# A change to a kernel

A Trainium2 kernel in Tile for eight cores. Each change is traced through the code before it is run; then its result is given, and at the end why.

## The inputs

From the reference program:

~~~python
kernel_name = 'mk_xattn_ffn_d1_seqx_r2_36c7b2'
~~~

The reference program's inputs, by name, type and shape, before any split over the cores:

~~~text
x: bfloat16 [32, 100, 512]
ctx_1024: bfloat16 [32, 722, 512]
L0_xattn_WQ: bfloat16 [512, 512]
L0_xattn_WK: bfloat16 [512, 512]
L0_xattn_WV: bfloat16 [512, 512]
L0_xattn_Wfc: bfloat16 [512, 512]
L0_xattn_bfc: bfloat16 [512]
L0_ffn_gate_w: bfloat16 [16, 512]
L0_ffn_Wg: bfloat16 [16, 1024, 512]
L0_ffn_Wu: bfloat16 [16, 1024, 512]
L0_ffn_Wd: bfloat16 [16, 512, 1024]
L0_ffn_Ws_g: bfloat16 [1024, 512]
L0_ffn_Ws_u: bfloat16 [1024, 512]
L0_ffn_Ws_d: bfloat16 [512, 1024]
~~~

## The kernel

This version passes the check below.

~~~python
import concourse.bass as bass
import concourse.tile as tile
from concourse import mybir
from concourse.masks import make_identity
from concourse.replica_groups import get_cc_xor_peer_info
BF = mybir.dt.bfloat16
F32 = mybir.dt.float32
ALU = mybir.AluOpType
ACT = mybir.ActivationFunctionType
AX = mybir.AxisListType.X
P = 128
NB = 4
T = 100
D = 512
DC = D // P
H = 16
DK = 32
E = 16
EL = 2
F = 1024
FC = F // P
CAP = 12
NT = NB * T
R = 8
SL = NB * CAP
NEG = -1e30
GROUP = [list(range(8))]
SEGS = [(0, 0, 0, 12, 0), (1, 0, 12, 4, 0), (1, 1, 0, 8, 4), (2, 1, 8, 8, 0), (2, 2, 0, 4, 8), (3, 2, 4, 12, 0)]
BLOCKS = {0: [0], 1: [0, 1], 2: [1, 2], 3: [2]}
def input_shard_spec():
    ax = ("core_a", "core_b", "hbm")
    return {
        "x": (ax, None, None),
        "ctx_1024": (ax, None, None),
        "L0_ffn_Wg": (ax, None, None),
        "L0_ffn_Wu": (ax, None, None),
        "L0_ffn_Wd": (ax, None, None),
    }
def kernel(tc, ins, outs):
    nc = tc.nc
    out = outs[0]
    x, ctx = ins["x"], ins["ctx_1024"]
    from contextlib import ExitStack
    es = ExitStack()
    with es:
        cp = es.enter_context(tc.tile_pool(name="const", bufs=1))
        wp = es.enter_context(tc.tile_pool(name="wts", bufs=1))
        ap = es.enter_context(tc.tile_pool(name="acts", bufs=1))
        sp = es.enter_context(tc.tile_pool(name="small", bufs=4))
        tp = es.enter_context(tc.tile_pool(name="tmp", bufs=3))
        att = ExitStack()
        aw = att.enter_context(tc.tile_pool(name="att", bufs=1))
        at = att.enter_context(tc.tile_pool(name="attmp", bufs=2))
        pp = es.enter_context(tc.tile_pool(name="ps", bufs=3, space=bass.MemoryType.PSUM))
        def ps(tag, shape, dt=F32):
            return pp.tile(shape, dt, name="ps_" + tag, tag=tag, bufs={"s": 2, "t": 2, "m": 2, "d": 2}[tag])
        xt = aw.tile([T, NB, D], BF, name="xt")
        ct = aw.tile([T, NB, D], BF, name="ct")
        bfc = cp.tile([T, D], BF, name="bfc")
        gw = cp.tile([E, D], BF, name="gw")
        nc.sync.dma_start(out=ct[:], in_=ctx[:, 0:T, :].rearrange("b t d -> t b d"))
        nc.scalar.dma_start(out=xt[:], in_=x[:, :, :].rearrange("b t d -> t b d"))
        def wload(name, src, rows, cols, wp=wp):
            t = wp.tile([P, cols // P, rows], BF, name=name)
            nc.sync.dma_start_transpose(out=t[:], in_=src)
            return t
        wk = wload("wk", ins["L0_xattn_WK"][:, :], D, D, aw)
        wq = wload("wq", ins["L0_xattn_WQ"][:, :], D, D, aw)
        wv = wload("wv", ins["L0_xattn_WV"][:, :], D, D, aw)
        nc.scalar.dma_start(out=bfc[:], in_=ins["L0_xattn_bfc"][:].unsqueeze(0).to_broadcast([T, D]))
        nc.scalar.dma_start(out=gw[:], in_=ins["L0_ffn_gate_w"][:, :])
        wfc = wload("wfc", ins["L0_xattn_Wfc"][:, :], D, D, aw)
        wsg = wload("wsg", ins["L0_ffn_Ws_g"][:, :], F, D)
        wsu = wload("wsu", ins["L0_ffn_Ws_u"][:, :], F, D)
        wsd = wload("wsd", ins["L0_ffn_Ws_d"][:, :], D, F)
        wg, wu, wd = [], [], []
        for e in range(EL):
            wg.append(wload("wg%d" % e, ins["L0_ffn_Wg"][e, :, :], F, D))
            wu.append(wload("wu%d" % e, ins["L0_ffn_Wu"][e, :, :], F, D))
        for e in range(EL):
            wd.append(wload("wd%d" % e, ins["L0_ffn_Wd"][e, :, :], D, F))
        zero = cp.tile([P, D], BF, name="zero")
        nc.vector.memset(zero[:].bitcast(F32), 0.0)
        ident = cp.tile([P, P], BF, name="ident")
        make_identity(nc, ident[:])
        mask = cp.tile([T, 4, T], BF, name="mask")
        nc.gpsimd.memset(mask[:], 0.0)
        nc.gpsimd.affine_select(out=mask[:], in_=mask[:], compare_op=ALU.is_ge, fill=NEG, base=0,
                                pattern=[[0, 4], [-1, T]], channel_multiplier=1)
        nhalf = cp.tile([T, NB], F32, name="nhalf")
        nc.vector.memset(nhalf[:], -0.5)
        onesP = cp.tile([P, T], F32, name="onesP")
        nc.vector.memset(onesP[:], 1.0)
        def stats(src, mv):
            st = sp.tile([T, 6], F32, name="st")
            nc.vector.bn_stats(st[:], src)
            nc.vector.bn_aggr(mv, st[:])
        def rstd_of(var, n):
            r = sp.tile([T, n], F32, name="rstd%d" % n)
            nc.vector.tensor_scalar(r[:], var, 1e-5, None, op0=ALU.add)
            nc.gpsimd.tensor_tensor(r[:], r[:], nhalf[:, :n], op=ALU.pow)
            return r
        man = ExitStack()
        man.enter_context(tc.manual_schedule(engines={mybir.EngineType.PE, mybir.EngineType.DVE, mybir.EngineType.Activation,
                                             mybir.EngineType.Pool}))
        kz = aw.tile([P, DC, 4, NT], BF, name="kz")
        for o in range(DC):
            (nc.vector if o < 2 else nc.gpsimd).memset(kz[:, o, :, :].bitcast(F32), 0.0)
        va = aw.tile([T, NB, H, DK + 1], BF, name="va")
        nc.gpsimd.memset(va[:, :, :, DK:DK + 1], 1.0)
        identf = cp.tile([P, P], F32, name="identf")
        make_identity(nc, identf[:])
        kT = aw.tile([P, DC, NT], BF, name="kT")
        qT = aw.tile([P, DC, NT], BF, name="qT")
        xT = aw.tile([P, DC, NT], BF, name="xT")
        cT = aw.tile([P, DC, NT], BF, name="cT")
        def warm(n, tag="s"):
            pz = ps(tag, [P, D])
            for _ in range(n):
                nc.tensor.matmul(pz[:], zero[:, 0:P], zero[:], start=True, stop=True)
        warm(7)
        for b in range(NB):
            pc = ps("t", [P, DC, T], BF)
            for c in range(DC):
                nc.tensor.transpose(pc[:, c, :], ct[:, b, c * P:(c + 1) * P], ident[:T, :T])
            nc.scalar.copy(cT[:, :, b * T:(b + 1) * T], pc[:])
        warm(2)
        mv1 = cp.tile([T, NB, 2], F32, name="mv1")
        rs1 = []
        def kz_copy(o):
            for i in range(4):
                s = slice(32 * i, 32 * i + 32)
                nc.vector.tensor_copy(kz[s, o, i, :], kT[s, o, :])
        def stats1(g):
            for b in (2 * g, 2 * g + 1):
                stats(xt[:, b, :], mv1[:, b, :])
            rs1.append(rstd_of(mv1[:, 2 * g:2 * g + 2, 1], 2))
        def norm1(b):
            xn = at.tile([T, D], BF, name="xn", bufs=4)
            nc.vector.tensor_scalar(xn[:], xt[:, b, :], mv1[:, b, 0:1], rs1[b // 2][:, b % 2:b % 2 + 1],
                                    op0=ALU.subtract, op1=ALU.mult)
            return xn
        def tr1(b, xn):
            px = ps("t", [P, DC, T], BF)
            for c in range(DC):
                nc.tensor.transpose(px[:, c, :], xn[:, c * P:(c + 1) * P], ident[:T, :T])
            nc.vector.tensor_copy(xT[:, :, b * T:(b + 1) * T], px[:])
        def st_v(b):
            pv = ps("d", [T, D])
            for c in range(DC):
                nc.tensor.matmul(pv[:], cT[:, c, b * T:(b + 1) * T], wv[:, c, :], start=c == 0, stop=c == DC - 1)
            nc.scalar.copy(va[:, b, :, 0:DK], pv[:].rearrange("p (h k) -> p h k", k=DK))
        stats1(0)
        stats1(1)
        for o in range(DC):
            pk = ps("m", [P, NT])
            for c in range(DC):
                nc.tensor.matmul(pk[:], wk[:, c, o * P:(o + 1) * P], cT[:, c, :], start=c == 0, stop=c == DC - 1)
            nc.scalar.copy(kT[:, o, :], pk[:])
        xn = [norm1(b) for b in range(NB)]
        for b in range(NB):
            tr1(b, xn[b])
        for o in range(DC):
            kz_copy(o)
        for o in range(DC):
            pq = ps("m", [P, NT])
            for c in range(DC):
                nc.tensor.matmul(pq[:], wq[:, c, o * P:(o + 1) * P], xT[:, c, :], start=c == 0, stop=c == DC - 1)
            nc.scalar.mul(qT[:, o, :], pq[:], DK ** -0.5)
        x1 = ap.tile([T, NB, D], F32, name="x1")
        for b in range(NB):
            nc.gpsimd.tensor_tensor(x1[:, b, :], xt[:, b, :], bfc[:], op=ALU.add)
        gwT = cp.tile([P, DC, E], F32, name="gwT")
        gsum = cp.tile([T, E], F32, name="gsum")
        ones = cp.tile([NB * E, T], F32, name="ones")
        nc.gpsimd.memset(ones[:], 1.0)
        jv = cp.tile([T, CAP], F32, name="jv")
        nc.gpsimd.iota(jv[:], pattern=[[1, CAP]], base=1, channel_multiplier=0, allow_small_or_imprecise_dtypes=True)
        wmat = ap.tile([T, NB, 2, EL, R, 16], BF, name="wmat")
        nc.gpsimd.memset(wmat[:].rearrange("p b k e r i -> p (b k e r i)").bitcast(F32), 0.0)
        hh = ap.tile([T, NB, D], BF, name="hh")
        hT = ap.tile([P, DC, NT], BF, name="hT")
        lg = ap.tile([T, NB, E], F32, name="lg")
        pex, pTs, yns, yTs, zs, rsb = {}, {}, {}, {}, {}, {}
        def st_a(b, o):
            bs = slice(b * T, (b + 1) * T)
            if o == 0:
                pex[b] = at.tile([T, H, T], BF, name="pex")
            s_ps = ps("s", [T, 4, T])
            nc.tensor.matmul(s_ps[:], ident[:T, :T], mask[:], start=True, stop=False)
            nc.tensor.matmul(s_ps[:], qT[:, o, bs], kz[:, o, :, bs], start=False, stop=True)
            nm = sp.tile([T, 4], F32, name="nm")
            nc.vector.tensor_reduce(nm[:], s_ps[:], axis=AX, op=ALU.max, negate=True)
            for i in range(4):
                nc.scalar.activation(pex[b][:, 4 * o + i, :], s_ps[:, i, :], ACT.Exp, bias=nm[:, i:i + 1])
        def st_b(b, g):
            if g == 0:
                pTs[b] = at.tile([T, H, T], BF, name="pT")
            pt = ps("t", [T, 8, T], BF)
            for h in range(8):
                nc.tensor.transpose(pt[:, h, :], pex[b][:, 8 * g + h, :], ident[:T, :T])
            nc.vector.tensor_copy(pTs[b][:, 8 * g:8 * g + 8, :], pt[:])
        def st_c(b, g):
            if g == 0:
                yns[b] = at.tile([T, H, DK], BF, name="yn")
            py = ps("m", [T, 8, DK + 1])
            for h in range(8):
                nc.tensor.matmul(py[:, h, :], pTs[b][:, 8 * g + h, :], va[:, b, 8 * g + h, :], start=True, stop=True)
            ri = sp.tile([T, 8], F32, name="ri")
            nc.vector.reciprocal(ri[:], py[:, :, DK])
            nc.vector.tensor_tensor(yns[b][:, 8 * g:8 * g + 8, :], py[:, :, 0:DK],
                                    ri[:].unsqueeze(2).to_broadcast([T, 8, DK]), op=ALU.mult)
        def st_d0(b):
            pyT = ps("d", [P, DC, T], BF)
            ynf = yns[b][:].rearrange("p h k -> p (h k)")
            for c in range(DC):
                nc.tensor.transpose(pyT[:, c, :], ynf[:, c * P:(c + 1) * P], ident[:T, :T])
            yTs[b] = at.tile([P, DC, T], BF, name="yT")
            nc.scalar.copy(yTs[b][:], pyT[:])
        def st_fc(b):
            pf = ps("d", [T, D])
            for c in range(DC):
                nc.tensor.matmul(pf[:], yTs[b][:, c, :], wfc[:, c, :], start=c == 0, stop=c == DC - 1)
            rsb[b] = pf
        def st_x1(b):
            nc.vector.tensor_tensor(x1[:, b, :], rsb[b][:], x1[:, b, :], op=ALU.add)
        def st_stat(b):
            mv = sp.tile([T, 2], F32, name="mv")
            stats(x1[:, b, :], mv[:])
            r = rstd_of(mv[:, 1:2], 1)
            rsb[b] = mv, r
        def st_ln(b):
            mv, r = rsb[b]
            nb = sp.tile([T, 1], F32, name="nb")
            nc.vector.scalar_tensor_tensor(nb[:], mv[:, 0:1], -1.0, r[:], op0=ALU.mult, op1=ALU.mult)
            nc.scalar.activation(hh[:, b, :], x1[:, b, :], ACT.Identity, bias=nb[:], scale=r[:])
            rsb[b] = r, nb
        def st_x1T(b):
            pxT = ps("d" if b < 1 else "s" if b < 3 else "t", [P, DC, T])
            for c in range(DC):
                nc.tensor.transpose(pxT[:, c, :], x1[:, b, c * P:(c + 1) * P], identf[:T, :T])
            zs[b] = at.tile([P, DC, T], F32, name="x1T", bufs=4)
            nc.scalar.copy(zs[b][:], pxT[:])
        def st_lg(b):
            pgl = ps("t", [T, E])
            for c in range(DC):
                nc.tensor.matmul(pgl[:], zs[b][:, c, :], gwT[:, c, :], start=c == 0, stop=c == DC - 1)
            r, nb = rsb[b]
            gm = sp.tile([T, E], F32, name="gm")
            nc.vector.tensor_scalar(gm[:], gsum[:], nb[:], None, op0=ALU.mult)
            nc.vector.scalar_tensor_tensor(lg[:, b, :], pgl[:], r[:], gm[:], op0=ALU.mult, op1=ALU.add)
        def st_hT(b):
            ph = ps("t", [P, DC, T], BF)
            for c in range(DC):
                nc.tensor.transpose(ph[:, c, :], hh[:, b, c * P:(c + 1) * P], ident[:T, :T])
            nc.scalar.copy(hT[:, :, b * T:(b + 1) * T], ph[:])
        def st_g():
            pg = ps("t", [P, DC, E], BF)
            for c in range(DC):
                nc.tensor.transpose(pg[:, c, :], gw[:, c * P:(c + 1) * P], ident[:E, :E])
            nc.vector.tensor_copy(gwT[:], pg[:])
            pg = ps("m", [T, E])
            for c in range(DC):
                nc.tensor.matmul(pg[:], onesP[:], gwT[:, c, :], start=c == 0, stop=c == DC - 1)
            nc.vector.tensor_copy(gsum[:], pg[:])
        hs = ap.tile([P, FC, NT], BF, name="hs")
        todo = [(pair, f) for pair in range(2) for f in range(FC)]
        pend_a, pend_d = [], []
        def up_pe(n):
            for _ in range(min(n, len(todo))):
                pair, f = todo.pop(0)
                ts = slice(pair * 2 * T, pair * 2 * T + 2 * T)
                fs = slice(f * P, (f + 1) * P)
                gu = ps("sm"[len(todo) % 2], [P, 2, 2 * T])
                for i, w in enumerate((wsg, wsu)):
                    for c in range(DC):
                        nc.tensor.matmul(gu[:, i, :], w[:, c, fs], hT[:, c, ts], start=c == 0, stop=c == DC - 1)
                pend_a.append((hs[:, f, ts], gu))
        def up_act(n):
            for _ in range(min(n, len(pend_a))):
                dst, gu = pend_a.pop(0)
                ga = tp.tile([P, 2 * T], BF, name="gs", bufs=6)
                nc.scalar.activation(ga[:], gu[:, 0, :], ACT.Gelu)
                pend_d.append((dst, ga, gu))
        def up_dve(n):
            for _ in range(min(n, len(pend_d))):
                dst, ga, gu = pend_d.pop(0)
                nc.vector.tensor_tensor(dst, ga[:], gu[:, 1, :], op=ALU.mult)
        def up(n):
            for _ in range(n):
                up_pe(1)
                up_act(1)
                up_dve(1)
        NU = 2 * NB
        def s_step(k):
            st_a(k // 2, 2 * (k % 2))
            st_a(k // 2, 2 * (k % 2) + 1)
        for k in range(NU - 1):
            s_step(k)
            if k < NB:
                st_v(k)
            if k == 0:
                st_g()
            b, odd = divmod(k, 2)
            if k >= 5 and odd:
                st_x1(b - 2)
            if k >= 2:
                st_c((k - 2) // 2, odd)
            if k >= 1:
                st_b((k - 1) // 2, (k - 1) % 2)
            if k >= 5 and odd:
                st_x1T(b - 2)
            if k >= 4 and not odd:
                st_fc(b - 2)
            if k >= 6 and not odd:
                st_stat(b - 3)
            if k >= 3 and odd:
                st_d0(b - 1)
        s_step(7)
        st_c(2, 1)
        st_b(3, 0)
        warm(3, "d")
        st_d0(2)
        st_c(3, 0)
        st_ln(0)
        st_b(3, 1)
        st_x1(1)
        st_fc(2)
        st_c(3, 1)
        st_x1T(1)
        st_hT(0)
        st_x1(2)
        st_d0(3)
        st_stat(1)
        st_x1T(2)
        st_stat(2)
        st_ln(1)
        st_fc(3)
        warm(2, "d")
        st_lg(0)
        st_hT(1)
        st_x1(3)
        st_stat(3)
        st_ln(2)
        up_pe(1)
        st_x1T(3)
        st_lg(1)
        up_pe(1)
        st_lg(2)
        st_hT(2)
        up_pe(1)
        st_ln(3)
        st_lg(3)
        up_pe(1)
        m = sp.tile([T, NB], F32, name="m")
        nc.vector.tensor_reduce(m[:], lg[:], axis=AX, op=ALU.max)
        nc.vector.tensor_tensor(lg[:], lg[:], m[:].unsqueeze(2).to_broadcast([T, NB, E]), op=ALU.subtract)
        ex = ap.tile([T, NB, E], F32, name="ex")
        nc.scalar.activation(ex[:], lg[:], ACT.Exp)
        st_hT(3)
        up_act(4)
        sm = sp.tile([T, NB], F32, name="sm")
        nc.vector.tensor_reduce(sm[:], ex[:], axis=AX, op=ALU.add)
        rs = sp.tile([T, NB], F32, name="rs")
        nc.vector.reciprocal(rs[:], sm[:])
        sc = ap.tile([T, NB, E], F32, name="sc")
        nc.vector.tensor_tensor(sc[:], ex[:], rs[:].unsqueeze(2).to_broadcast([T, NB, E]), op=ALU.mult)
        NE = NB * E
        pst = ps("d", [NE, T])
        nc.tensor.transpose(pst[:], sc[:].rearrange("p b e -> p (b e)"), identf[:T, :T])
        scT = ap.tile([NE, T], F32, name="scT")
        nc.vector.tensor_copy(scT[:], pst[:])
        m8a = sp.tile([NE, 8], F32, name="m8a")
        nc.vector.max(m8a[:], scT[:])
        sc2 = ap.tile([NE, T], F32, name="sc2")
        nc.vector.match_replace(sc2[:], m8a[:], scT[:], -1.0)
        up_dve(2)
        up_pe(2)
        up_act(2)
        m8b = sp.tile([NE, 8], F32, name="m8b")
        nc.vector.max(m8b[:], sc2[:])
        maskT = ap.tile([NE, T], F32, name="maskT")
        nc.vector.tensor_scalar(maskT[:], scT[:], m8b[:, 3:4], None, op0=ALU.is_ge)
        up_dve(1)
        posT = ap.tile([NE, T], F32, name="posT")
        nc.vector.tensor_tensor_scan(posT[:], ones[:], maskT[:], 0.0, op0=ALU.mult, op1=ALU.add)
        mposT = ap.tile([NE, T], BF, name="mposT")
        nc.vector.tensor_tensor(mposT[:], posT[:], maskT[:], op=ALU.mult)
        pmp = ps("d", [T, NE], BF)
        nc.tensor.transpose(pmp[:], mposT[:], ident[:NE, :NE])
        up_dve(2)
        up_pe(3)
        up_act(2)
        oh = ap.tile([T, NB, E, CAP], BF, name="oh")
        snd = ap.tile([P, R, EL, DC, NB, CAP], BF, name="snd")
        rcv = ap.tile([P, R, EL, DC, SL], BF, name="rcv")
        for b in range(NB):
            if b == 2:
                up_dve(1)
            nc.vector.tensor_tensor(oh[:, b, :, :], pmp[:, b * E:(b + 1) * E].unsqueeze(2).to_broadcast([T, E, CAP]),
                                    jv[:].unsqueeze(1).to_broadcast([T, E, CAP]), op=ALU.is_equal)
        for b in range(NB):
            for c2 in range(2):
                pd = ps("td"[c2], [P, 2, E * CAP])
                for c in range(2):
                    cc_ = 2 * c2 + c
                    nc.tensor.matmul(pd[:, c, :], hh[:, b, cc_ * P:(cc_ + 1) * P],
                                     oh[:, b, :, :].rearrange("p e j -> p (e j)"), start=True, stop=True)
                dst = snd[:, :, :, 2 * c2:2 * c2 + 2, b, :].rearrange("p s e c j -> p c (s e) j")
                src = pd[:].rearrange("p c (s j) -> p c s j", j=CAP)
                if c2:
                    nc.scalar.copy(dst, src)
                else:
                    nc.vector.tensor_copy(dst, src)
            up_dve(1)
            up_pe(1)
            up_act(1)
        att.close()
        fp = es.enter_context(tc.tile_pool(name="ffn", bufs=1))
        flat = rcv[:].rearrange("p r e c s -> p r (e c s)")
        with tc.collective(replica_groups=GROUP, shared_outs=[flat], sems=1) as cc:
            (sem0,) = cc.sems
            cc.remote_dma_broadcast_einops(flat, snd[:].rearrange("p r e c b j -> p r (e c b j)"),
                                           remote_sem=sem0, rearrange="R p S f -> S p R f")
            man.close()
            cc.wait_inc(sem0, 16, acquire=[rcv[:]])
        eos = [fp.tile([P, EL, D], BF, name="eos%d" % k) for k in range(3)]
        eor = [fp.tile([P, EL, D], BF, name="eor%d" % k) for k in range(3)]
        fin = [fp.tile([T, D], BF, name="fin%d" % b) for b in range(NB)]
        gat = [fp.tile([T, R, D], BF, name="gat%d" % b) for b in range(NB)]
        shared = [t[:] for t in eor] + [t[:] for t in gat]
        with tc.collective(replica_groups=GROUP, shared_outs=shared, sems=7) as cc:
            sem = list(cc.sems)
            wT = ap.tile([P, EL, 6, T], BF, name="wT")
            blk = {}
            n = 0
            for b in range(NB):
                for kk, k in enumerate(BLOCKS[b]):
                    blk[(b, k)] = n
                    n += 1
            for (b, k, i0, ni, j0) in SEGS:
                kk = BLOCKS[b].index(k)
                for e in range(EL):
                    nc.gpsimd.tensor_tensor(
                        wmat[:, b, kk, e, :, i0:i0 + ni],
                        oh[:, b, :, j0:j0 + ni].rearrange("p (r e) j -> p e r j", e=EL)[:, e, :, :],
                        sc[:, b, :].rearrange("p (r e) -> p e r", e=EL)[:, e, :].unsqueeze(2).to_broadcast([T, R, ni]),
                        op=ALU.mult)
            def ffn_up(wgt, wut, rhs_of, n, hdst, split):
                for f in range(FC):
                    fs = slice(f * P, (f + 1) * P)
                    g_ps, u_ps = ps("s", [P, n]), ps("m", [P, n])
                    for c in range(DC):
                        nc.tensor.matmul(g_ps[:], wgt[:, c, fs], rhs_of(c), start=c == 0, stop=c == DC - 1)
                    for c in range(DC):
                        nc.tensor.matmul(u_ps[:], wut[:, c, fs], rhs_of(c), start=c == 0, stop=c == DC - 1)
                    ga = tp.tile([P, NT], BF, name="ga")
                    nc.scalar.activation(ga[:, :n], g_ps[:], ACT.Gelu)
                    if split:
                        nc.vector.tensor_tensor(
                            hdst[:, f, :, :, :].rearrange("p k r i -> p r k i"),
                            ga[:, :n].rearrange("p (r k i) -> p r k i", r=R, k=3),
                            u_ps[:].rearrange("p (r k i) -> p r k i", r=R, k=3), op=ALU.mult)
                    else:
                        nc.vector.tensor_tensor(hdst[:, f, :], ga[:, :n], u_ps[:], op=ALU.mult)
            up_act(4)
            up_dve(4)
            up(2 * FC)
            for e in range(EL):
                pw = ps("t", [P, 6, T], BF)
                for (b, k), n in blk.items():
                    kk = BLOCKS[b].index(k)
                    nc.tensor.transpose(pw[:, n, :], wmat[:, b, kk, e, :, :].rearrange("p r i -> p (r i)"), ident[:T, :T])
                nc.vector.tensor_copy(wT[:, e, :, :], pw[:])
            def shared_down(b, po, stop):
                for f in range(FC):
                    nc.tensor.matmul(po[:], hs[:, f, b * T:(b + 1) * T], wsd[:, f, :], start=f == 0, stop=stop and f == FC - 1)
            for b in range(2):
                po = ps("t", [T, D])
                shared_down(b, po, True)
                nc.vector.tensor_tensor(x1[:, b, :], po[:], x1[:, b, :], op=ALU.add)
            he = [fp.tile([P, FC, 3, R, 16], BF, name="he%d" % e) for e in range(EL)]
            for e in range(EL):
                ffn_up(wg[e], wu[e], lambda c: rcv[:, :, e, c, :], R * SL, he[e], True)
            def expert_down(k):
                for e in range(EL):
                    pe2 = ps("t", [P, D])
                    for f in range(FC):
                        nc.tensor.matmul(pe2[:], he[e][:, f, k, :, :].rearrange("p r i -> p (r i)"), wd[e][:, f, :],
                                         start=f == 0, stop=f == FC - 1)
                    if e:
                        nc.scalar.copy(eos[k][:, e, :], pe2[:])
                    else:
                        nc.vector.tensor_copy(eos[k][:, e, :], pe2[:])
                cc.remote_dma_broadcast_einops(
                    eor[k][:].rearrange("p e d -> p (e d)"), eos[k][:].rearrange("p e d -> p (e d)"),
                    remote_sem=sem[k], rearrange="R (S p) f -> S (R p) f")
                cc.wait_inc(sem[k], 16, acquire=[eor[k][:]])
            ov = out.rearrange("(r b) t d -> b t r d", b=NB)
            pos = {}
            def combine(b):
                if b < 2:
                    pos[b] = ps("m", [T, D])
                last = (BLOCKS[b][-1], EL - 1)
                first = (BLOCKS[b][0], 0)
                for k in BLOCKS[b]:
                    for e in range(EL):
                        nc.tensor.matmul(pos[b][:], wT[:, e, blk[(b, k)], :], eor[k][:, e, :],
                                         start=b < 2 and (k, e) == first, stop=(k, e) == last)
                nc.vector.tensor_tensor(fin[b][:], pos[b][:], x1[:, b, :], op=ALU.add)
                peers = [get_cc_xor_peer_info(r, xor_bit=r) for r in range(1, R)]
                total = sum(bin(p.peer_dma_mask).count("1") for p in peers)
                for arm in tc.SwitchCoreId([mybir.EngineType.Pool, mybir.EngineType.SP], n=128):
                    r = arm.logical % R
                    if r:
                        peer = get_cc_xor_peer_info(arm.logical, xor_bit=r)
                        cc.remote_dma(gat[b][:, r, :], fin[b][:], remote_sem=sem[3 + b], pid=peer.peer_pid,
                                      routing_id=peer.peer_routing_id, dma_engine_mask=peer.peer_dma_mask)
                    else:
                        nc.sync.dma_start(out=ov[b][:, 0, :], in_=fin[b][:])
                        cc.wait_inc(sem[3 + b], total, acquire=[gat[b][:]])
                        nc.sync.dma_start(out=ov[b][:, 1:R, :], in_=gat[b][:, 1:R, :])
            expert_down(0)
            expert_down(1)
            combine(0)
            expert_down(2)
            combine(1)
            for b in (2, 3):
                pos[b] = ps("s", [T, D])
                shared_down(b, pos[b], False)
                combine(b)
~~~

## The check

Each version is built for the chip and then run in the instruction-level simulator with its race detector on. The run must end, and the outputs must be finite and agree with the reference within bounds. A version can fail by a data race, a semaphore race, a deadlock, NaN or inf, wrong values, a read of memory that it has not written, or a refusal by the build. The simulator fills memory that was never written with NaN and refuses most reads of bytes that still belong to an earlier tile. Tile gives a tile its slot at its first write; tiles of one tag take their slots in the order in which the code first writes them, while other ready work may be reordered; a deadlock over slots is found when the kernel is built. The race detector takes semaphore waits and drains, with what follows from them, as order. Queue order serves between TensorE's matmuls and transposes, except in the row-tile case below; on another engine it does not order a compute instruction's write after an earlier compute instruction's read, whatever the distance. It also counts as data races, when nothing orders them, two engines on one PSUM bank and 32-partition quadrant, reads included; two matmuls from different row tiles of one tiling mode into one bank and quadrant; and two Pool instructions in which different Q7 cores both read or both write the same 16 partitions, the cores being counted from each operand's start partition. A wait on an engine's compute instruction covers its earlier compute instructions. Most reads of SBUF or PSUM bytes last written under another tensor's name are refused, padding included.

## Change 1, to the kernel above

~~~diff
--- before.py
+++ after.py
@@ -58,8 +58,8 @@
         ct = aw.tile([T, NB, D], BF, name="ct")
         bfc = cp.tile([T, D], BF, name="bfc")
         gw = cp.tile([E, D], BF, name="gw")
-        nc.sync.dma_start(out=ct[:], in_=ctx[:, 0:T, :].rearrange("b t d -> t b d"))
-        nc.scalar.dma_start(out=xt[:], in_=x[:, :, :].rearrange("b t d -> t b d"))
+        nc.sync.dma_start(out=xt[:], in_=x[:, :, :].rearrange("b t d -> t b d"))
+        nc.scalar.dma_start(out=ct[:], in_=ctx[:, 0:T, :].rearrange("b t d -> t b d"))
         def wload(name, src, rows, cols, wp=wp):
             t = wp.tile([P, cols // P, rows], BF, name=name)
             nc.sync.dma_start_transpose(out=t[:], in_=src)
@@ -95,11 +95,9 @@
             st = sp.tile([T, 6], F32, name="st")
             nc.vector.bn_stats(st[:], src)
             nc.vector.bn_aggr(mv, st[:])
-        def rstd_of(var, n):
-            r = sp.tile([T, n], F32, name="rstd%d" % n)
-            nc.vector.tensor_scalar(r[:], var, 1e-5, None, op0=ALU.add)
-            nc.gpsimd.tensor_tensor(r[:], r[:], nhalf[:, :n], op=ALU.pow)
-            return r
+        def rstd_of(var, r, n):
+            nc.gpsimd.tensor_scalar(r, var, 1e-5, None, op0=ALU.add)
+            nc.gpsimd.tensor_tensor(r, r, nhalf[:, :n], op=ALU.pow)
         man = ExitStack()
         man.enter_context(tc.manual_schedule(engines={mybir.EngineType.PE, mybir.EngineType.DVE, mybir.EngineType.Activation,
                                              mybir.EngineType.Pool}))
@@ -134,7 +132,9 @@
         def stats1(g):
             for b in (2 * g, 2 * g + 1):
                 stats(xt[:, b, :], mv1[:, b, :])
-            rs1.append(rstd_of(mv1[:, 2 * g:2 * g + 2, 1], 2))
+            r = sp.tile([T, 2], F32, name="rstd2")
+            rstd_of(mv1[:, 2 * g:2 * g + 2, 1], r[:], 2)
+            rs1.append(r)
         def norm1(b):
             xn = at.tile([T, D], BF, name="xn", bufs=4)
             nc.vector.tensor_scalar(xn[:], xt[:, b, :], mv1[:, b, 0:1], rs1[b // 2][:, b % 2:b % 2 + 1],
@@ -224,17 +224,13 @@
             rsb[b] = pf
         def st_x1(b):
             nc.vector.tensor_tensor(x1[:, b, :], rsb[b][:], x1[:, b, :], op=ALU.add)
+        mv2 = cp.tile([T, NB, 2], F32, name="mv2")
+        r2 = cp.tile([T, NB], F32, name="r2")
         def st_stat(b):
-            mv = sp.tile([T, 2], F32, name="mv")
-            stats(x1[:, b, :], mv[:])
-            r = rstd_of(mv[:, 1:2], 1)
-            rsb[b] = mv, r
-        def st_ln(b):
-            mv, r = rsb[b]
-            nb = sp.tile([T, 1], F32, name="nb")
-            nc.vector.scalar_tensor_tensor(nb[:], mv[:, 0:1], -1.0, r[:], op0=ALU.mult, op1=ALU.mult)
-            nc.scalar.activation(hh[:, b, :], x1[:, b, :], ACT.Identity, bias=nb[:], scale=r[:])
-            rsb[b] = r, nb
+            stats(x1[:, b, :], mv2[:, b, :])
+            rstd_of(mv2[:, b, 1:2], r2[:, b:b + 1], 1)
+            nc.gpsimd.tensor_scalar(hh[:, b, :], x1[:, b, :], mv2[:, b, 0:1], r2[:, b:b + 1],
+                                    op0=ALU.subtract, op1=ALU.mult)
         def st_x1T(b):
             pxT = ps("d" if b < 1 else "s" if b < 3 else "t", [P, DC, T])
             for c in range(DC):
@@ -242,13 +238,12 @@
             zs[b] = at.tile([P, DC, T], F32, name="x1T", bufs=4)
             nc.scalar.copy(zs[b][:], pxT[:])
         def st_lg(b):
-            pgl = ps("t", [T, E])
+            pgl = ps("d", [T, E])
             for c in range(DC):
                 nc.tensor.matmul(pgl[:], zs[b][:, c, :], gwT[:, c, :], start=c == 0, stop=c == DC - 1)
-            r, nb = rsb[b]
-            gm = sp.tile([T, E], F32, name="gm")
-            nc.vector.tensor_scalar(gm[:], gsum[:], nb[:], None, op0=ALU.mult)
-            nc.vector.scalar_tensor_tensor(lg[:, b, :], pgl[:], r[:], gm[:], op0=ALU.mult, op1=ALU.add)
+            rsb[b] = pgl
+        def st_lgd(b):
+            nc.vector.scalar_tensor_tensor(lg[:, b, :], gsum[:], mv2[:, b, 0:1], rsb[b][:], op0=ALU.mult, op1=ALU.subtract)
         def st_hT(b):
             ph = ps("t", [P, DC, T], BF)
             for c in range(DC):
@@ -264,31 +259,41 @@
                 nc.tensor.matmul(pg[:], onesP[:], gwT[:, c, :], start=c == 0, stop=c == DC - 1)
             nc.vector.tensor_copy(gsum[:], pg[:])
         hs = ap.tile([P, FC, NT], BF, name="hs")
-        todo = [(pair, f) for pair in range(2) for f in range(FC)]
-        pend_a, pend_d = [], []
+        todo = [(pair, f, i) for pair in range(2) for f in range(FC) for i in range(2)]
+        pend_a, pend_d, cur = [], [], {}
         def up_pe(n):
             for _ in range(min(n, len(todo))):
-                pair, f = todo.pop(0)
+                pair, f, i = todo.pop(0)
                 ts = slice(pair * 2 * T, pair * 2 * T + 2 * T)
                 fs = slice(f * P, (f + 1) * P)
-                gu = ps("sm"[len(todo) % 2], [P, 2, 2 * T])
-                for i, w in enumerate((wsg, wsu)):
-                    for c in range(DC):
-                        nc.tensor.matmul(gu[:, i, :], w[:, c, fs], hT[:, c, ts], start=c == 0, stop=c == DC - 1)
-                pend_a.append((hs[:, f, ts], gu))
+                if i == 0:
+                    cur[0] = ps("sm"[f % 2], [P, 2, 2 * T])
+                gu = cur[0]
+                w = (wsg, wsu)[i]
+                for c in range(DC):
+                    nc.tensor.matmul(gu[:, i, :], w[:, c, fs], hT[:, c, ts], start=c == 0, stop=c == DC - 1)
+                if i:
+                    pend_a.append((hs[:, f, ts], gu))
         def up_act(n):
             for _ in range(min(n, len(pend_a))):
                 dst, gu = pend_a.pop(0)
-                ga = tp.tile([P, 2 * T], BF, name="gs", bufs=6)
+                ga = tp.tile([P, 2 * T], BF, name="gs", bufs=5)
                 nc.scalar.activation(ga[:], gu[:, 0, :], ACT.Gelu)
                 pend_d.append((dst, ga, gu))
         def up_dve(n):
             for _ in range(min(n, len(pend_d))):
                 dst, ga, gu = pend_d.pop(0)
                 nc.vector.tensor_tensor(dst, ga[:], gu[:, 1, :], op=ALU.mult)
+        def up_pool(n):
+            for _ in range(min(n, len(pend_a))):
+                up_act(1)
+                dst, ga, gu = pend_d.pop(0)
+                ub = tp.tile([P, 2 * T], BF, name="ub", bufs=2)
+                nc.scalar.copy(ub[:], gu[:, 1, :])
+                nc.gpsimd.tensor_tensor(dst, ga[:], ub[:], op=ALU.mult)
         def up(n):
             for _ in range(n):
-                up_pe(1)
+                up_pe(2)
                 up_act(1)
                 up_dve(1)
         NU = 2 * NB
@@ -310,55 +315,50 @@
                 st_b((k - 1) // 2, (k - 1) % 2)
             if k >= 5 and odd:
                 st_x1T(b - 2)
+                st_stat(b - 2)
             if k >= 4 and not odd:
                 st_fc(b - 2)
-            if k >= 6 and not odd:
-                st_stat(b - 3)
             if k >= 3 and odd:
                 st_d0(b - 1)
         s_step(7)
         st_c(2, 1)
         st_b(3, 0)
-        warm(3, "d")
+        st_hT(0)
+        st_lg(0)
+        st_x1(1)
         st_d0(2)
+        st_lgd(0)
         st_c(3, 0)
-        st_ln(0)
         st_b(3, 1)
-        st_x1(1)
         st_fc(2)
+        st_x1T(1)
+        st_x1(2)
         st_c(3, 1)
-        st_x1T(1)
-        st_hT(0)
-        st_x1(2)
-        st_d0(3)
         st_stat(1)
         st_x1T(2)
         st_stat(2)
-        st_ln(1)
+        st_d0(3)
+        st_lg(1)
+        st_lgd(1)
         st_fc(3)
-        warm(2, "d")
-        st_lg(0)
-        st_hT(1)
         st_x1(3)
         st_stat(3)
-        st_ln(2)
-        up_pe(1)
+        st_lg(2)
+        st_lgd(2)
         st_x1T(3)
-        st_lg(1)
-        up_pe(1)
-        st_lg(2)
+        st_hT(1)
         st_hT(2)
-        up_pe(1)
-        st_ln(3)
         st_lg(3)
-        up_pe(1)
+        st_lgd(3)
+        nc.vector.tensor_tensor(lg[:], lg[:], r2[:].unsqueeze(2).to_broadcast([T, NB, E]), op=ALU.mult)
         m = sp.tile([T, NB], F32, name="m")
-        nc.vector.tensor_reduce(m[:], lg[:], axis=AX, op=ALU.max)
+        nc.vector.tensor_reduce(m[:], lg[:], axis=AX, op=ALU.min)
         nc.vector.tensor_tensor(lg[:], lg[:], m[:].unsqueeze(2).to_broadcast([T, NB, E]), op=ALU.subtract)
         ex = ap.tile([T, NB, E], F32, name="ex")
-        nc.scalar.activation(ex[:], lg[:], ACT.Exp)
+        nc.scalar.activation(ex[:], lg[:], ACT.Exp, scale=-1.0)
+        up_pe(2)
         st_hT(3)
-        up_act(4)
+        up_pe(3)
         sm = sp.tile([T, NB], F32, name="sm")
         nc.vector.tensor_reduce(sm[:], ex[:], axis=AX, op=ALU.add)
         rs = sp.tile([T, NB], F32, name="rs")
@@ -366,7 +366,7 @@
         sc = ap.tile([T, NB, E], F32, name="sc")
         nc.vector.tensor_tensor(sc[:], ex[:], rs[:].unsqueeze(2).to_broadcast([T, NB, E]), op=ALU.mult)
         NE = NB * E
-        pst = ps("d", [NE, T])
+        pst = ps("t", [NE, T])
         nc.tensor.transpose(pst[:], sc[:].rearrange("p b e -> p (b e)"), identf[:T, :T])
         scT = ap.tile([NE, T], F32, name="scT")
         nc.vector.tensor_copy(scT[:], pst[:])
@@ -374,29 +374,26 @@
         nc.vector.max(m8a[:], scT[:])
         sc2 = ap.tile([NE, T], F32, name="sc2")
         nc.vector.match_replace(sc2[:], m8a[:], scT[:], -1.0)
-        up_dve(2)
+        up_pe(3)
+        up_pool(4)
         up_pe(2)
-        up_act(2)
+        up_pool(1)
         m8b = sp.tile([NE, 8], F32, name="m8b")
         nc.vector.max(m8b[:], sc2[:])
         maskT = ap.tile([NE, T], F32, name="maskT")
         nc.vector.tensor_scalar(maskT[:], scT[:], m8b[:, 3:4], None, op0=ALU.is_ge)
-        up_dve(1)
         posT = ap.tile([NE, T], F32, name="posT")
         nc.vector.tensor_tensor_scan(posT[:], ones[:], maskT[:], 0.0, op0=ALU.mult, op1=ALU.add)
         mposT = ap.tile([NE, T], BF, name="mposT")
         nc.vector.tensor_tensor(mposT[:], posT[:], maskT[:], op=ALU.mult)
-        pmp = ps("d", [T, NE], BF)
+        pmp = ps("t", [T, NE], BF)
         nc.tensor.transpose(pmp[:], mposT[:], ident[:NE, :NE])
-        up_dve(2)
-        up_pe(3)
-        up_act(2)
+        up_pe(2)
+        up_pool(1)
         oh = ap.tile([T, NB, E, CAP], BF, name="oh")
         snd = ap.tile([P, R, EL, DC, NB, CAP], BF, name="snd")
         rcv = ap.tile([P, R, EL, DC, SL], BF, name="rcv")
         for b in range(NB):
-            if b == 2:
-                up_dve(1)
             nc.vector.tensor_tensor(oh[:, b, :, :], pmp[:, b * E:(b + 1) * E].unsqueeze(2).to_broadcast([T, E, CAP]),
                                     jv[:].unsqueeze(1).to_broadcast([T, E, CAP]), op=ALU.is_equal)
         for b in range(NB):
@@ -408,13 +405,12 @@
                                      oh[:, b, :, :].rearrange("p e j -> p (e j)"), start=True, stop=True)
                 dst = snd[:, :, :, 2 * c2:2 * c2 + 2, b, :].rearrange("p s e c j -> p c (s e) j")
                 src = pd[:].rearrange("p c (s j) -> p c s j", j=CAP)
-                if c2:
+                if c2 or b == 3:
                     nc.scalar.copy(dst, src)
                 else:
                     nc.vector.tensor_copy(dst, src)
-            up_dve(1)
             up_pe(1)
-            up_act(1)
+        up_pool(2)
         att.close()
         fp = es.enter_context(tc.tile_pool(name="ffn", bufs=1))
         flat = rcv[:].rearrange("p r e c s -> p r (e c s)")
@@ -426,10 +422,12 @@
             cc.wait_inc(sem0, 16, acquire=[rcv[:]])
         eos = [fp.tile([P, EL, D], BF, name="eos%d" % k) for k in range(3)]
         eor = [fp.tile([P, EL, D], BF, name="eor%d" % k) for k in range(3)]
-        fin = [fp.tile([T, D], BF, name="fin%d" % b) for b in range(NB)]
-        gat = [fp.tile([T, R, D], BF, name="gat%d" % b) for b in range(NB)]
+        fin = [fp.tile([T, D], BF, name="fin%d" % b) for b in range(NB - 1)]
+        fin += [fp.tile([T, D // 2], BF, name="fin3%d" % h) for h in range(2)]
+        gat = [fp.tile([T, R, D], BF, name="gat%d" % b) for b in range(NB - 1)]
+        gat += [fp.tile([T, R, D // 2], BF, name="gat3%d" % h) for h in range(2)]
         shared = [t[:] for t in eor] + [t[:] for t in gat]
-        with tc.collective(replica_groups=GROUP, shared_outs=shared, sems=7) as cc:
+        with tc.collective(replica_groups=GROUP, shared_outs=shared, sems=8) as cc:
             sem = list(cc.sems)
             wT = ap.tile([P, EL, 6, T], BF, name="wT")
             blk = {}
@@ -466,18 +464,20 @@
             up_act(4)
             up_dve(4)
             up(2 * FC)
+            assert not todo and not pend_a and not pend_d
             for e in range(EL):
                 pw = ps("t", [P, 6, T], BF)
                 for (b, k), n in blk.items():
                     kk = BLOCKS[b].index(k)
                     nc.tensor.transpose(pw[:, n, :], wmat[:, b, kk, e, :, :].rearrange("p r i -> p (r i)"), ident[:T, :T])
                 nc.vector.tensor_copy(wT[:, e, :, :], pw[:])
-            def shared_down(b, po, stop):
+            def shared_down(b, po, cols):
                 for f in range(FC):
-                    nc.tensor.matmul(po[:], hs[:, f, b * T:(b + 1) * T], wsd[:, f, :], start=f == 0, stop=stop and f == FC - 1)
+                    nc.tensor.matmul(po[:, cols], hs[:, f, b * T:(b + 1) * T], wsd[:, f, cols], start=f == 0,
+                                     stop=b < 2 and f == FC - 1)
             for b in range(2):
                 po = ps("t", [T, D])
-                shared_down(b, po, True)
+                shared_down(b, po, slice(0, D))
                 nc.vector.tensor_tensor(x1[:, b, :], po[:], x1[:, b, :], op=ALU.add)
             he = [fp.tile([P, FC, 3, R, 16], BF, name="he%d" % e) for e in range(EL)]
             for e in range(EL):
@@ -498,34 +498,39 @@
                 cc.wait_inc(sem[k], 16, acquire=[eor[k][:]])
             ov = out.rearrange("(r b) t d -> b t r d", b=NB)
             pos = {}
-            def combine(b):
+            def combine(b, q, cols):
                 if b < 2:
                     pos[b] = ps("m", [T, D])
                 last = (BLOCKS[b][-1], EL - 1)
                 first = (BLOCKS[b][0], 0)
                 for k in BLOCKS[b]:
                     for e in range(EL):
-                        nc.tensor.matmul(pos[b][:], wT[:, e, blk[(b, k)], :], eor[k][:, e, :],
+                        nc.tensor.matmul(pos[b][:, cols], wT[:, e, blk[(b, k)], :], eor[k][:, e, cols],
                                          start=b < 2 and (k, e) == first, stop=(k, e) == last)
-                nc.vector.tensor_tensor(fin[b][:], pos[b][:], x1[:, b, :], op=ALU.add)
+                nc.vector.tensor_tensor(fin[q][:], pos[b][:, cols], x1[:, b, cols], op=ALU.add)
                 peers = [get_cc_xor_peer_info(r, xor_bit=r) for r in range(1, R)]
                 total = sum(bin(p.peer_dma_mask).count("1") for p in peers)
                 for arm in tc.SwitchCoreId([mybir.EngineType.Pool, mybir.EngineType.SP], n=128):
                     r = arm.logical % R
                     if r:
                         peer = get_cc_xor_peer_info(arm.logical, xor_bit=r)
-                        cc.remote_dma(gat[b][:, r, :], fin[b][:], remote_sem=sem[3 + b], pid=peer.peer_pid,
+                        cc.remote_dma(gat[q][:, r, :], fin[q][:], remote_sem=sem[3 + q], pid=peer.peer_pid,
                                       routing_id=peer.peer_routing_id, dma_engine_mask=peer.peer_dma_mask)
                     else:
-                        nc.sync.dma_start(out=ov[b][:, 0, :], in_=fin[b][:])
-                        cc.wait_inc(sem[3 + b], total, acquire=[gat[b][:]])
-                        nc.sync.dma_start(out=ov[b][:, 1:R, :], in_=gat[b][:, 1:R, :])
+                        nc.sync.dma_start(out=ov[b][:, 0, cols], in_=fin[q][:])
+                        cc.wait_inc(sem[3 + q], total, acquire=[gat[q][:]])
+                        nc.sync.dma_start(out=ov[b][:, 1:R, cols], in_=gat[q][:, 1:R, :])
+            full = slice(0, D)
             expert_down(0)
             expert_down(1)
-            combine(0)
+            combine(0, 0, full)
             expert_down(2)
-            combine(1)
-            for b in (2, 3):
-                pos[b] = ps("s", [T, D])
-                shared_down(b, pos[b], False)
-                combine(b)
+            combine(1, 1, full)
+            pos[2] = ps("s", [T, D])
+            shared_down(2, pos[2], full)
+            combine(2, 2, full)
+            for h in range(2):
+                cols = slice(h * D // 2, (h + 1) * D // 2)
+                pos[3] = ps("s", [T, D])
+                shared_down(3, pos[3], cols)
+                combine(3, 3 + h, cols)
~~~

### Trace

1. The diff, in order:
 - Loads: `xt` moves to the sync queue and `ct` to the scalar queue.
 - `rstd_of(var, r, n)`: both operations on Pool, in place, into a caller's tile.
 - `stats1`: allocates `rstd2` itself.
 - `st_stat`: new `mv2` [T,NB,2] and `r2` [T,NB]; Pool now writes `hh`; `st_ln` is gone.
 - `st_lg`: PSUM tag "t" becomes "d"; new `st_lgd`, with negated logits.
 - `todo` becomes 32 half steps; `gs` bufs 6 to 5; new `up_pool` with `ub`.
 - Stage order changed, two warms dropped; softmax uses min and `scale=-1.0`; `pst`, `pmp` go to "t".
 - `snd` copies for b == 3 go to ScalarE.
 - `fin`/`gat` for batch 3 are split in halves; `sems=8`; `shared_down` and `combine` take `cols`.

2. Loads. Do the swapped queues lose an order? Both tiles keep their names and shapes, and their readers (`st_v` through `cT`, `stats`) depend on the tiles, not the queue. The crossbar transposes all stay on sync, so no second transposing stream appears. Closed.

3. `rstd_of` on Pool. Operands are `mv1[:, 2g:2g+2, 1]` (SBUF, [T,2]), `r` and `nhalf`: no PSUM, which the Trainium skill's GPSIMD page forbids to Pool. That page also warns that consecutive Pool instructions do not synchronise the Q7 cores. Every operand here starts at partition 0, so core k rereads only its own 16 partitions, and Tile tracks the read-after-write on `r`. The `pow` overwrites an operand it reads itself, element for element. No earlier Pool reader of those bytes exists.

4. `hh` on Pool: `nc.gpsimd.tensor_scalar(hh[:, b, :], x1[:, b, :], mv2[:, b, 0:1], r2[:, b:b + 1], op0=ALU.subtract, op1=ALU.mult)`. Two fp32 [T,1] scalars of one dtype, all SBUF. The value is (x1 - mean)*rstd, the same as the old `Identity` with bias -mean*rstd. Is `x1` final by then? For b=0, k=5: `st_x1(0)`, `st_x1T(0)`, `st_stat(0)`; for 1, 2, 3 each `st_x1(b)` stands above `st_stat(b)`. `mv2` and `r2` columns are each written once before use. Yes.

5. Logit sign. `st_lgd` gives gsum*mean - x1·gw, the negative of the centred logit. Multiplying by `r2` yields -logit. Min of that is -max(logit); subtracting gives max - logit; `Exp` with scale -1 gives exp(logit - max). `sc` is unchanged but for rounding, in fp32. `st_lgd` reads `gsum` (SBUF) and `rsb[b]` (PSUM): one PSUM tensor input, as VectorE allows.

6. `rsb` holds `pf`, then `pgl`. Is one overwritten early? For b=0: fc at k=4, x1 at k=5, lg after the loop. For b=1: fc at k=6, `st_x1(1)`, then `st_lg(1)`. For b=2: `st_fc(2)`, `st_x1(2)`, `st_lg(2)`. For b=3: fc, x1, lg. Never early.

7. Tag "d", two slots, four engines in written order. Can a writer precede the reader that frees its slot?
 - fc(1) at k=6 is live; `st_d0(1)` was freed by its copy, so lg(0) takes that slot.
 - `st_x1(1)` frees fc(1) before `st_d0(2)`.
 - `st_lgd(0)` frees lg(0) before `st_fc(2)`.
 - `st_x1(2)` frees that before `st_d0(3)`; the d0(2) slot is already copied.
 - lg(1) is read by `st_lgd(1)` before fc(3); fc(3) by `st_x1(3)` before lg(2); lg(3) follows lgd(2).
 Each release is written above the next claim, so no cycle.

8. Tag "t": hT(0) then st_b(3,1): hT(0) is copied inline. x1T(3), hT(1), hT(2), hT(3), pst: all inline readers. pmp lives until the four `oh` operations, all above the first `pd`. No cycle. x1T(1) and x1T(2) on "s" are inline too.

9. Half steps. `up_pe(2)`: f0 in s. `up_pe(3)`: f1 in m, f2 first half in s. `up_pe(3)`: f2 second half, f3 in m. Four are pending and two slots per tag are full. `up_pool(4)` empties them before f4 (s); `up_pool(1)`, f5 (m), `up_pool(1)`, then the b loop's four half steps make f6 and f7, and `up_pool(2)` drains them. That is 16 halves, pair 0 exactly. Pair 0 needs `hT` columns 0..199, written by hT(0) and hT(1), both above.

10. Does splitting a `gu` bank hurt accumulation? The second half's start clears bits for the whole bank but not data, and the first half is already complete. `if i: pend_a.append(...)` keeps ScalarE readers behind both halves. One group is open at a time in that bank.

11. `up_pool`: ScalarE reads both halves of `gu`, Pool reads `ga` and `ub` in SBUF and writes `hs`. `ub` has two slots, each freed by the inline Pool multiply; `gs` likewise. Reuse crosses engines, so Tile places a wait. `pend_d.pop(0)` takes the entry just appended, since the list is empty before. After `man.close()`, `up_act(4)` and `up_dve(4)` find nothing; `up(2 * FC)` consumes 16 halves in 8 trips, so the assertion holds.

12. Space: `ub` adds 800 bytes, one `gs` slot leaves 400; `mv`, `nb`, `gm`, `rstd1` go. `fin` and `gat` keep their totals. Growth is negligible.

13. Halves of batch 3. q = 3, 4; `fin` has 5 entries, `gat` 5, semaphores 3+4 = 7 < 8. h=0: cols 0..255, h=1: 256..511. Shapes agree: `fin[q]` [T,256], `pos[b][:, cols]`, `ov[b][:, 1:R, cols]` with `gat[q][:, 1:R, :]` [T,7,256]. Each half has its own `gat` and its own semaphore, so `total` counts increments of one transfer per peer; only bytes per row changed.

14. PSUM "s" for pos[2], pos[3], pos[3]: the third claim needs pos[2], freed by the `fin[2]` add written above. Each half starts with f == 0, continues into `combine` without start, and only the written columns are read. No stale bits or unwritten columns. Do core 0's waits block a peer? Peers' sends of batch 3 need only `eor` blocks already sent.

15. Weighing: the riskiest new access is the Pool write of `hh` from `mv2` and `r2`, closed by its start partition 0 and Tile's tracking; next comes the slot order of "d", closed by step 7. What remains open is only whether the builder takes the eighth semaphore and the Pool two-scalar operation; no printed line speaks against either. The forecast is a pass.

Verdict before the run: it passes the check (chance of passing: 87 in 100).

### Result

The version passed the check.

## Why change 1 passed

A near version deadlocked:

~~~text
concourse.bass_interp.DeadlockException: Deadlock detected!
Tile ps_d_824 (needed by I-825, InstMatmult from kernel.py::223) is waiting for a slot of tag 'd' of pool 'ps' (bufs=2); all of that tag's slots are held by ps_d_732, ps_d_819.
If the tiles on a line above must be live at the same time, raise bufs= for their tag or give some of them another tag.
Core 0, ins I-826, InstMatmult from kernel.py::223 deadlocked waiting for instruction I-825, InstMatmult from kernel.py::223 to start in instruction I-826
Core 0, ins I-827, InstMatmult from kernel.py::223 deadlocked waiting for instruction I-826, InstMatmult from kernel.py::223 to start in instruction I-827
[cut]
~~~

From that version to this one:

~~~diff
--- before.py
+++ after.py
@@ -328,4 +328,5 @@
         st_x1(1)
         st_d0(2)
+        st_lgd(0)
         st_c(3, 0)
         st_b(3, 1)
@@ -339,14 +340,15 @@
         st_d0(3)
         st_lg(1)
+        st_lgd(1)
         st_fc(3)
         st_x1(3)
         st_stat(3)
         st_lg(2)
+        st_lgd(2)
         st_x1T(3)
         st_hT(1)
         st_hT(2)
         st_lg(3)
-        for b in range(NB):
-            st_lgd(b)
+        st_lgd(3)
         nc.vector.tensor_tensor(lg[:], lg[:], r2[:].unsqueeze(2).to_broadcast([T, NB, E]), op=ALU.mult)
         m = sp.tile([T, NB], F32, name="m")
~~~

The place most easily broken is tag "d", whose two slots now also hold the logit tiles: `pgl = ps("d", [T, E])`. Such a tile stays held until `st_lgd` reads it.

In the near version all four `st_lgd` calls stood in a loop after `st_lg(3)`. There `st_lg(0)` and `st_lg(1)` each took a slot and kept it, and `st_fc(3)` then asked for a third. The vector engine could not help: the loop stood behind `st_x1(3)`, which needs `st_fc(3)`, and the code's `manual_schedule` covers PE and DVE.

The message shows this. ps_d_824 waits while ps_d_732 and ps_d_819 hold "d". By the diff's line offsets, kernel.py::223 is the matmul of `st_fc`. Walked in code order, `st_fc(3)` is the only `st_fc` claim that finds both slots held, so the two holders are the tiles of `st_lg(0)` and `st_lg(1)`.

In the passing version `st_lgd(0)` stands before `st_fc(2)`, `st_lgd(1)` before `st_fc(3)` and `st_lgd(2)` before `st_lg(3)`, so at most one logit tile is unread when another "d" tile is claimed. The deciding rule comes from the check's text and the message: a tag's tiles are first written in code order, and a claim waits when both slots are held.

The trace in hindsight. The forecast was right. Step 7 decided it, walking "d" claim by claim through `st_lgd(0)`, `st_lgd(1)` and `st_lgd(2)`.

False in step 7: "Each release is written above the next claim". `st_x1(1)` stands after the claim of `st_lg(0)`, and `st_lgd(0)` after that of `st_d0(2)`; two slots allow this.

Loose in step 1: of the two operations in `rstd_of` only the `pow` works in place; the add reads `var` and writes `r`.

False in step 4: "`mv2` and `r2` columns are each written once before use". Each `r2` column is written twice, by the add and then by the in-place `pow`.

False in step 14: "need only `eor` blocks already sent". Batch 3 also needs `wT`, `hs`, `wsd` and `x1`, all local.

The pass settles step 15's doubts, the eighth semaphore and the two-scalar Pool operation, for the build and simulator; no run on a chip is shown.

To carry over. When a PSUM tile moves to another tag and its reader becomes a separate call under `manual_schedule`, walk that tag's claims in code order and check that each reader comes before the claim that would find all of the tag's slots held, or at least before the work on its engine that needs that claim.
